# A change to a kernel

A Trainium2 kernel in raw Bass. Each change is traced through the code before it is run; then its result is given, and at the end why.

## The inputs

From the reference program:

~~~python
kernel_name = 'mk_xattn_seq_d2_seqx_r8_ae75f2'
~~~

The reference program's inputs, by name, type and shape:

~~~text
x: float32 [4, 256, 256]
ctx_2048: float32 [4, 256, 256]
mask_1x1xSxS2_fc1: float32 [1, 1, 256, 256]
mask_Bx1xSxS2_ff1: float32 [4, 1, 256, 256]
L0_xattn_ln1_s: float32 [256]
L0_xattn_ln1_b: float32 [256]
L0_xattn_w_qkv: float32 [256, 768]
L0_xattn_b_qkv: float32 [768]
L0_xattn_w_ao: float32 [256, 256]
L0_xattn_b_ao: float32 [256]
L0_xattn_ln2_s: float32 [256]
L0_xattn_ln2_b: float32 [256]
L0_xattn_w_q: float32 [256, 256]
L0_xattn_b_q: float32 [256]
L0_xattn_w_kv: float32 [256, 512]
L0_xattn_b_kv: float32 [512]
L0_xattn_w_co: float32 [256, 256]
L0_xattn_b_co: float32 [256]
L0_xattn_ln3_s: float32 [256]
L0_xattn_ln3_b: float32 [256]
L0_xattn_w1: float32 [256, 1024]
L0_xattn_b1: float32 [1024]
L0_xattn_w2: float32 [1024, 256]
L0_xattn_b2: float32 [256]
L1_xattn_ln1_scale: float32 [256]
L1_xattn_ln1_offset: float32 [256]
L1_xattn_wq1: float32 [256, 2048]
L1_xattn_bq1: float32 [2048]
L1_xattn_wk1: float32 [256, 2048]
L1_xattn_bk1: float32 [2048]
L1_xattn_wv1: float32 [256, 2048]
L1_xattn_bv1: float32 [2048]
L1_xattn_wo1: float32 [2048, 256]
L1_xattn_bo1: float32 [256]
L1_xattn_bias_k1: float32 [1, 1, 16, 128]
L1_xattn_bias_v1: float32 [1, 1, 16, 128]
L1_xattn_ln2_scale: float32 [256]
L1_xattn_ln2_offset: float32 [256]
L1_xattn_wq2: float32 [256, 2048]
L1_xattn_bq2: float32 [2048]
L1_xattn_wk2: float32 [256, 2048]
L1_xattn_bk2: float32 [2048]
L1_xattn_wv2: float32 [256, 2048]
L1_xattn_bv2: float32 [2048]
L1_xattn_wo2: float32 [2048, 256]
L1_xattn_bo2: float32 [256]
L1_xattn_bias_k2: float32 [1, 1, 16, 128]
L1_xattn_bias_v2: float32 [1, 1, 16, 128]
L1_xattn_ln_mlp_scale: float32 [256]
L1_xattn_ln_mlp_offset: float32 [256]
L1_xattn_w_fc1: float32 [256, 1024]
L1_xattn_b_fc1: float32 [1024]
L1_xattn_w_fc2: float32 [1024, 256]
L1_xattn_b_fc2: float32 [256]
~~~

## The kernel

This version passes the check below. Parts that the changes do not touch are left out, as marked.

~~~python
from contextlib import ExitStack
import concourse.bass as bass
import concourse.mybir as mybir
P = 128
B, S, D = 4, 256, 256
TOK = B * S
NT = TOK // P
KD = D // P
QT = S // P
H0, HD0 = 16, 16
H1, HD1 = 16, 128
FF = 1024
NF = FF // P
CH = 512
PAIRS = H1 // 2
PH = 2
STEPS = 2 * B
EPS = 1e-5
MASKED = 10000.0
HG = P // HD0
TURN_LAG, PV_LAG = 3, 4
SP = S + 2
VEC = {}
# ... lines 24 to 30 left out
NVEC = _at
ROWS = ("b_ao", "b_co", "b2", "bo1", "bo2", "b_fc2")
def build(nc, x_in, enc_in, mask_self, mask_cross, consts, vec_in, row_in, w_qkv_in, w_ao_in, w_q_in, w_kv_in,
          w_co_in, w1_in, w2_in, wf1_in, wf2_in, wqk_in, wv_in, wo_in, vb_in, out):
    f32, f32r = mybir.dt.float32, mybir.dt.float32r
    ALU = mybir.AluOpType
    ACT = mybir.ActivationFunctionType
    AX = mybir.AxisListType
    ds = bass.ds
    with ExitStack() as ctx:
        def sb(name, shape, dt=f32):
            return in_turn.enter_context(nc.sbuf_tensor(name, shape, dt))
        def sem(name):
            return ctx.enter_context(nc.semaphore(name))
        in_turn = ctx
        x_acc = sb("x_acc", [P, NT, D])
        encT = sb("encT", [P, KD, TOK], f32)
        encTh = sb("encTh", [P, KD, TOK], f32r)
        encTl = sb("encTl", [P, KD, TOK], f32r)
        const = sb("const", [P, P + HG])
        ident = const[:, 0:P]
        head_rows = [const[:, P + j:P + j + 1] for j in range(HG)]
        vec = sb("vec", [P, NVEC])
        row = sb("row", [1, len(ROWS), D])
        ones = sb("ones", [1, P])
        neg_half = sb("neg_half", [P, NT])
        zeros = sb("zeros", [P, 1])
        stats = sb("stats", [P, NT, 6])
        mean_var = sb("mean_var", [P, NT, 2])
        var_eps = sb("var_eps", [P, NT])
        rstd = sb("rstd", [P, NT])
        xn = sb("xn", [P, NT, D])
        w_up = sb("w_up", [P, KD, FF])
        w_down = sb("w_down", [P, NF, D])
        hT = sb("hT", [P, KD, TOK])
        enc_tok = hT[:, :, :].rearrange("p k (h n) -> p (k h) n", n=D)
        raw_qk = [sb(f"raw_qk{i}", [P, 2, KD, HD1]) for i in range(2)]
        raw_v = sb("raw_v", [P, KD, 2 * HD1])
        raw_o = sb("raw_o", [P, 2, D])
        raw_vb = sb("raw_vb", [P, 2, 2 * HD1])
        bkh = sb("bkh", [P, PH * H1], f32r)
        bkl = sb("bkl", [P, PH * H1], f32r)
        in_turn = ExitStack()
        gelu_h = sb("gelu_h", [P, NF, CH], f32r)
        in_turn.close()
        in_turn = ctx
        ch = sb("ch", [P, 2, TOK], f32r)
        cl = sb("cl", [P, 2, TOK], f32r)
        first = ExitStack()
        in_turn = first
        w_qkv = sb("w_qkv", [P, KD, 3 * D])
        w_ao = sb("w_ao", [P, KD, D])
        w_q = sb("w_q", [P, KD, D])
        w_kv = sb("w_kv", [P, KD, 2 * D])
        w_co = sb("w_co", [P, KD, D])
        hb = sb("hb", [P, KD, S])
        encb = sb("encb", [P, KD, S])
        q0h, q0l = sb("q0h", [P, KD, S], f32r), sb("q0l", [P, KD, S], f32r)
        kxh, kxl = sb("kxh", [P, KD, S], f32r), sb("kxl", [P, KD, S], f32r)
        kph = [sb(f"kph{i}", [P, S], f32r) for i in range(4)]
        kpl = [sb(f"kpl{i}", [P, S], f32r) for i in range(4)]
        v0 = sb("v0", [P, QT, H0, HD0 + P])
        msk_next, msk, pen = sb("msk_next", [P, QT, S]), sb("msk", [P, QT, S]), sb("pen", [P, QT, S])
        tm = [sb(f"tm{i}", [P, QT, S]) for i in range(2)]
        um = [sb(f"um{i}", [P, QT, S]) for i in range(2)]
        umin = sb("umin", [P, 2, QT])
        p0 = [sb(f"p0_{i}", [P, QT, S]) for i in range(2)]
        psum0 = sb("psum0", [P, 4, QT])
        rsum0 = sb("rsum0", [P, 4, QT])
        pn0 = [sb(f"pn0_{i}", [P, QT, S]) for i in range(4)]
        pt0 = [sb(f"pt0_{i}", [P, QT, S]) for i in range(2)]
        ct0 = sb("ct0", [P, KD, S])
        first.close()
        in_turn = ctx
        hTh = sb("hTh", [P, KD, TOK], f32r)
        hTl = sb("hTl", [P, KD, TOK], f32r)
        in_turn = ExitStack()
        w_up_h, w_up_l = sb("w_up_h", [P, KD, FF], f32r), sb("w_up_l", [P, KD, FF], f32r)
        w_down_h, w_down_l = sb("w_down_h", [P, NF, D], f32r), sb("w_down_l", [P, NF, D], f32r)
        gelu_l = sb("gelu_l", [P, NF, CH], f32r)
        gelu = [sb(f"gelu{i}", [P, CH]) for i in range(2)]
        in_turn.close()
        in_turn = ctx
        qh = sb("qh", [P, 2, TOK], f32r)
        ql = sb("ql", [P, 2, TOK], f32r)
# ... lines 116 to 131 left out
        rs = sb("rs", [P, 4, QT])
        pn = [sb(f"pn{i}", [P, QT, S]) for i in range(2)]
        pth = [sb(f"pth{i}", [P, QT, S], f32r) for i in range(2)]
        ptl = [sb(f"ptl{i}", [P, QT, S], f32r) for i in range(2)]
        bank = [ctx.enter_context(nc.psum_tensor(f"bank{i}", [P, CH], f32)) for i in range(8)]
        d_wqkv = sem("d_wqkv")
        d_x0 = sem("d_x0")
        d_x, d_enc, d_const, d_vec, d_row = sem("d_x"), sem("d_enc"), sem("d_const"), sem("d_vec"), sem("d_row")
        d_m, d_w0, d_up = sem("d_m"), sem("d_w0"), sem("d_up")
        d_up2 = sem("d_up2")
        d_qk = [sem("d_qk0"), sem("d_qk1")]
        d_v, d_o, d_vb, d_out = sem("d_v"), sem("d_o"), sem("d_vb"), sem("d_out")
        init = sem("init")
        enc_mm, enc_ev = sem("enc_mm"), sem("enc_ev")
        enc_hi, enc_lo = sem("enc_hi"), sem("enc_lo")
        ln_st, ln_mv, ln_eps, ln_rstd, ln_xn = (sem(n) for n in ("ln_st", "ln_mv", "ln_eps", "ln_rstd", "ln_xn"))
        ln_mm, ln_ev = sem("ln_mm"), sem("ln_ev")
        h_hi, h_lo = sem("h_hi"), sem("h_lo")
        a_encb, a_mask = sem("a_encb"), sem("a_mask")
        a_qmm, a_qev, a_kmm, a_kev, a_vmm, a_vev = (sem(n) for n in ("a_qmm", "a_qev", "a_kmm", "a_kev", "a_vmm", "a_vev"))
        a_kp, a_s, a_t, a_u, a_p, a_rs, a_pn, a_tmm, a_tev, a_pv, a_cev = (sem(n) for n in (
            "a_kp", "a_s", "a_t", "a_u", "a_p", "a_rs", "a_pn", "a_tmm", "a_tev", "a_pv", "a_cev"))
        a_qhi, a_khi = sem("a_qhi"), sem("a_khi")
        a_zero = sem("a_zero")
        a_omm, a_x = sem("a_omm"), sem("a_x")
# ... lines 157 to 165 left out
        PAST = 4
        def start_counts(eng, *signals):
            for signal in signals:
                eng.sem_inc(signal, PAST)
        def col(name, i=0):
            return vec[:, ds(VEC[name] + i, 1)]
        HALF = NT // 2
        def ln_l0(a, b):
            return (a, 2 * a, QT, 2 * b, 0)
        def ln_half(k, half):
            return (2 * B + 2 * k + half, 4 * B + NT * k + HALF * half, HALF, HALF * half, HALF * half)
        def before(a, kind, b):
            return (0, B - 1) if isinstance(a, int) and a == B else (kind, b - 1)
        def group_is_key(i):
            return i % 2 == 0
        def group_head(i):
            return (i % 4) // 2
        def held(eng, reg, value):
            if isinstance(value, int):
                return value
            eng.reg_mov(reg, value)
            return reg
        def all_l0(attention):
            def loop(eng):
                attention(0, 0, 0, True, (0, 1))
                with eng.Fori(1, B - 1) as b:
                    attention(b, 0, b, False, (0, b + 1))
                attention(B - 1, 0, B - 1, False, (1, 0))
                attention(B, 1, 0, False, (1, 1))
                with eng.Fori(1, B - 1) as b:
                    attention(b + B, 1, b, False, (1, b + 1))
                attention(2 * B - 1, 1, B - 1, False, None)
            return loop
        def weight_part(i):
            if i < NF // 2:
                at = slice(i * 2 * P, (i + 1) * 2 * P)
                return tuple(w[:, :, at] for w in (w_up, w_up_h, w_up_l))
            at = slice(2 * i - NF, 2 * i - NF + 2)
            return tuple(w[:, at, :] for w in (w_down, w_down_h, w_down_l))
        block = ctx.enter_context(nc.Block())
        @block.sync
        def _(sp):
            count_reg = sp.alloc_register()
            x_tiles = x_in.rearrange("(t p) d -> p t d", p=P)
            sp.dma_start(x_acc[:, 0:QT, :], x_tiles[:, 0:QT, :]).then_inc(d_x0, 16)
            sp.dma_start(const[:, :], consts).then_inc(d_const, 16)
            sp.dma_start(vec[:, :], vec_in).then_inc(d_vec, 16)
            sp.dma_start(w_qkv[:, :, :], w_qkv_in.rearrange("(k p) n -> p k n", p=P)).then_inc(d_wqkv, 16)
            sp.dma_start(msk_next[:, :, :], mask_self.rearrange("(t p) k -> p t k", p=P)).then_inc(d_m, 16)
            sp.dma_start(row[:, :, :], row_in).then_inc(d_row, 16)
            sp.dma_start(x_acc[:, QT:NT, :], x_tiles[:, QT:NT, :]).then_inc(d_x, 16)
            sp.dma_start(enc_tok, enc_in.rearrange("(t p) d -> p t d", p=P)).then_inc(d_enc, 16)
            for wt, src in ((w_ao, w_ao_in), (w_q, w_q_in), (w_kv, w_kv_in), (w_co, w_co_in)):
                sp.dma_start(wt[:, :, :], src.rearrange("(k p) n -> p k n", p=P)).then_inc(d_w0, 16)
            sp.dma_start(w_up[:, :, :], w1_in.rearrange("(k p) n -> p k n", p=P)).then_inc(d_up, 16)
            sp.dma_start(w_down[:, :, :], w2_in.rearrange("(k p) n -> p k n", p=P)).then_inc(d_up, 16)
            def load_pair(n, first):
                for i in range(2):
                    if not first:
                        sp.wait_ge(w_qk, n * 4 + 2 * i - 2)
                    sp.dma_start(raw_qk[i][:, :, :, :], wqk_in[ds(n * 2 + i, 1)].rearrange(
                        "a p (c k m) -> p (a c) k m", c=2, k=KD)).then_inc(d_qk[i], 16)
                    if i == 0:
# ... lines 229 to 234 left out
                        sp.dma_start(raw_vb[:, :, :], vb_in[ds(n, 1)].rearrange(
                            "a (c m) -> a c m", c=2).to_broadcast([P, 2, 2 * HD1])).then_inc(d_vb, 16)
                if not first:
                    sp.wait_ge(w_o, n * 2)
# ... lines 239 to 260 left out
        def _(pool):
            count_reg = pool.alloc_register()
            other_reg = pool.alloc_register()
            start_counts(pool, v_lo)
            pool.memset(ones[:, :], 1.0).then_inc(init, 1)
            pool.memset(neg_half[:, :], -0.5).then_inc(init, 1)
            pool.memset(zeros[:, :], 0.0).then_inc(init, 1)
            pool.wait_ge(init, 3)
            pool.wait_ge(d_vec, 16)
            pool.tensor_scalar(bkh[:, :], vec[:, VEC["bias_k"]:VEC["bias_k"] + PH * H1], 1.0, 1.0,
                               ALU.mult, ALU.mult).then_inc(init, 1)
            pool.wait_ge(init, 4)
            pool.tensor_tensor(bkl[:, :], vec[:, VEC["bias_k"]:VEC["bias_k"] + PH * H1], bkh[:, :],
                               ALU.subtract).then_inc(init, 1)
            def layer_norm(call):
                c, t0, n, _, at = call
                count = held(pool, count_reg, t0 + n)
                pool.wait_ge(init, 3)
                pool.wait_ge(ln_mv, count)
                pool.tensor_scalar(var_eps[:, at:at + n], mean_var[:, at:at + n, 1], 1.0, EPS, ALU.mult,
                                   ALU.add).then_inc(ln_eps, 1)
                pool.wait_ge(ln_eps, c + 1)
                pool.tensor_tensor(rstd[:, at:at + n], var_eps[:, at:at + n], neg_half[:, 0:n], ALU.pow).then_inc(ln_rstd, 1)
            pool.wait_ge(d_const, 16)
            def key_rows(g, h, unit):
                if h % HG == 0:
                    count = held(pool, count_reg, unit + 1)
                else:
                    count = None
                if isinstance(g, int) and g < 4:
                    used = None
                else:
                    used = held(pool, other_reg, g - 3)
                pool.wait_ge(init, 3)
                if count is not None:
                    pool.wait_ge(a_kev, count)
                if used is not None:
                    pool.wait_ge(a_s, used)
                for dst, src in ((kph, kxh), (kpl, kxl)):
                    pool.tensor_scalar(dst[h % 4][:, :], src[:, h // HG, :], head_rows[h % HG],
                                       -float(HD0) ** -0.5, ALU.mult, ALU.mult).then_inc(a_kp, 1)
            def normalise(g, h):
                count = held(pool, count_reg, g + 1)
                turned = None if isinstance(g, int) and g < 4 else held(pool, other_reg, g - 3)
                pool.wait_ge(init, 3)
                pool.wait_ge(a_rs, count)
                if turned is not None:
                    pool.wait_ge(a_tmm, turned)
                for t in range(QT):
                    pool.tensor_scalar(pn0[h % 4][:, t, :], p0[h % 2][:, t, :], rsum0[:, h % 4, t:t + 1], 1.0,
                                       ALU.mult, ALU.mult).then_inc(a_pn, 1)
            def attention0(a, kind, b, first, next):
                g = a * H0
                if first:
                    layer_norm(ln_l0(0, 0))
                    key_rows(0, 0, 0)
                    key_rows(1, 1, 0)
                for s in range(H0):
                    if s + 2 < H0:
                        key_rows(g + s + 2, s + 2, a * 2 + (s + 2) // HG)
                    elif next is not None:
                        key_rows(g + s + 2, s + 2 - H0, a * 2 + 2)
                    if s >= 1:
                        normalise(g + s - 1, s - 1)
                    elif not first:
                        normalise(g - 1, H0 - 1)
                    if s == 5 and next is not None:
                        layer_norm(ln_l0(a + 1, 0))
                        if next[0] == 1:
                            pool.wait_ge(enc_ev, NT)
                            pool.wait_ge(a_vmm, a * 2 + 2)
                            pool.tensor_copy(encb[:, :, :], encT[:, :, ds(next[1] * S, S)]).then_inc(a_encb, 1)
                    if s == 5 and next is None:
                        layer_norm(ln_half(0, 0))
                if next is None:
                    normalise(g + H0 - 1, H0 - 1)
            all_l0(attention0)(pool)
            def mlp_weights_lo(m, parts):
                for i in parts:
                    raw, hi, lo = weight_part(i)
                    pool.wait_ge(m_whi, NF * m + i + 1)
                    pool.tensor_tensor(lo, raw, hi, ALU.subtract).then_inc(m_wlo, 1)
            mlp_weights_lo(0, range(NF // 2))
            layer_norm(ln_half(0, 1))
            mlp_weights_lo(0, range(NF // 2, NF))
            pool.wait_ge(enc_hi, 1)
            pool.tensor_tensor(encTl[:, :, :], encT[:, :, :], encTh[:, :, :], ALU.subtract).then_inc(enc_lo, 1)
            layer_norm(ln_half(1, 0))
            def split_lo(lo, raw, hi, s):
                pool.tensor_tensor(lo, raw, hi, ALU.subtract).then_inc(s, 1)
            def qk_lo(n, i):
                pool.wait_ge(w_qk, n * 4 + 2 * i + 1)
                split_lo(wqk_l[i][:, :, :, :], raw_qk[i][:, :, :, :], wqk_h[i][:, :, :, :], w_qk)
            def v_lo_(n):
                pool.wait_ge(w_v, n * 2 + 1)
                split_lo(wv_l[:, :, :], raw_v[:, :, :], wv_h[:, :, :], w_v)
            def v_bias_(n):
                pool.wait_ge(d_vb, n * 16 + 16)
                pool.wait_ge(v_t, PAST + n * 4)
                split_lo(v_bias[:, :], raw_vb[:, 0, :], raw_vb[:, 1, :], w_vb)
            def o_lo_(n):
                pool.wait_ge(w_o, n * 2 + 1)
                split_lo(wo_l[:, :, :], raw_o[:, :, :], wo_h[:, :, :], w_o)
            def key_bias(n, c, scores_done):
                count = held(pool, count_reg, PAST + scores_done)
                pool.wait_ge(init, 3)
                pool.wait_ge(s_mm, count)
                for dst, src in ((kh, bkh), (kl, bkl)):
                    pool.tensor_copy(dst[:, :, 2 * c:2 * c + 2, S:SP], src[:, ds(n * 2, 2)].unsqueeze(
                        2).unsqueeze(3).to_broadcast([P, 2, 2, 2])).then_inc(kb, 1)
            def norm(g, s):
                count = held(pool, count_reg, g + 1)
                turned = held(pool, other_reg, PAST + g - 1)
                pool.wait_ge(init, 3)
                pool.wait_ge(t_mm, turned)
                pool.wait_ge(s_rs, count)
                for t in range(QT):
                    pool.tensor_scalar(pn[s % 2][:, t, :], pr[s % 4][:, t, 0:S], rs[:, s % 4, t:t + 1], 1.0,
                                       ALU.mult, ALU.mult).then_inc(s_pn, 1)
            def value_lo(n, j):
                pool.wait_ge(v_hi, n * 4 + j + 1)
                pool.tensor_tensor(vl[:, 2 * j:2 * j + 2, :], vt[j % 2][:, :, :], vh[:, 2 * j:2 * j + 2, :],
                                   ALU.subtract).then_inc(v_lo, 1)
            def pair(n, first, last):
                for s in range(STEPS):
# ... lines 386 to 425 left out
                pair(n0 + (PAIRS - 1), False, True)
                layer_norm(ln_half(ph + 2, 0))
            mlp_weights_lo(1, range(NF // 2))
            layer_norm(ln_half(PH + 1, 1))
            mlp_weights_lo(1, range(NF // 2, NF))
        @block.scalar
        def _(act):
            count_reg = act.alloc_register()
            start_counts(act, s_exp)
            act.wait_ge(init, 3)
            act.activation(v0[:, :, :, HD0:HD0 + P], zeros[:, 0:1].unsqueeze(2).unsqueeze(3).to_broadcast(
                [P, QT, H0, P]), ACT.Copy).then_inc(a_zero, 1)
            act.wait_ge(d_vec, 16)
            def ln_out(call, dst, banks, scale, offset):
                _, t0, n, _, at = call
                for j in range(n // 2):
                    count = held(act, count_reg, t0 // 2 + j + 1)
                    act.wait_ge(d_vec, 16)
                    act.wait_ge(ln_mm, count)
                    for k in range(KD):
                        act.activation(dst[:, k, (at + 2 * j) * P:(at + 2 * j + 2) * P],
                                       bank[banks[j]][:, k * S:(k + 1) * S],
                                       ACT.Identity, bias=offset(k), scale=scale(k)).then_inc(ln_ev, 1)
                    if dst is hT:
                        act.wait_ge(ln_ev, t0 + 2 * j + 2)
                        tokens = slice((at + 2 * j) * P, (at + 2 * j + 2) * P)
                        act.activation(hTh[:, :, tokens], hT[:, :, tokens], ACT.Copy).then_inc(h_hi, 1)
            def queries(unit, kind):
                u, m = unit
                act.wait_ge(a_qmm, u + 1)
                act.activation(q0h[:, m, :], bank[7 - m][:, 0:S], ACT.Identity,
                               bias=col(("bq_s", "bq_c")[kind], m), scale=1.0).then_inc(a_qhi, 1)
            def keys(unit, kind):
                u, m = unit
                act.wait_ge(a_kmm, u + 1)
                act.activation(kxh[:, m, :], bank[6 + m][:, 0:S], ACT.Identity,
                               bias=col(("bk_s", "bk_c")[kind], m), scale=1.0).then_inc(a_khi, 1)
            def vals(unit):
                u, m = unit
                act.wait_ge(a_vmm, u + 1)
                for t in range(QT):
                    act.activation(v0[:, t, m * HG:(m + 1) * HG, 0:HD0], bank[7 - m][:, t * P:(t + 1) * P].rearrange(
                        "p (h d) -> p h d", h=HG), ACT.Copy).then_inc(a_vev, 1)
            def context(unit, kind):
                u, m = unit
                act.wait_ge(a_pv, u * HG + HG)
                act.activation(ct0[:, m, :], bank[4 + m][:, 0:S], ACT.Identity,
                               bias=col(("bv_s", "bv_c")[kind], m), scale=1.0).then_inc(a_cev, 1)
            def attention0(a, kind, b, first, next):
                g = a * H0
                def normed(a, kind):
                    names = (("ln1_s", "ln1_b"), ("ln2_s", "ln2_b"))[kind]
                    ln_out(ln_l0(a, 0), hb, (6,), lambda k: col(names[0], k), lambda k: col(names[1], k))
                def pt(g, h):
                    act.wait_ge(a_tmm, g + 1)
                    if not (isinstance(g, int) and g < 2):
                        act.wait_ge(a_pv, g - 1)
                    act.activation(pt0[h % 2][:, :, :], bank[2 + h % 2][:, :], ACT.Copy).then_inc(a_tev, 1)
                if first:
                    normed(0, 0)
                    queries((0, 0), 0)
                    keys((0, 0), 0)
                    vals((0, 0))
                for s in range(H0):
                    if s >= TURN_LAG or not first:
                        pt(g + s - TURN_LAG, (s - TURN_LAG) % H0)
                    act.wait_ge(a_u, (g + s) * 2 + 2)
                    if not (isinstance(g, int) and g + s < 2):
                        act.wait_ge(a_pn, (g + s) * 2 - 2)
                    for t in range(QT):
                        act.activation(p0[s % 2][:, t, :], um[s % 2][:, t, :], ACT.Exp, bias=umin[:, s % 2, t:t + 1],
                                       scale=-1.0, accum_out=psum0[:, s % 4, t:t + 1]).then_inc(a_p, 1)
                    if first and s < NT // 2:
                        act.wait_ge(enc_mm, s + 1)
                        for k in range(KD):
                            act.activation(encT[:, k, 2 * s * P:(2 * s + 2) * P], bank[5][:, k * S:(k + 1) * S],
                                           ACT.Copy).then_inc(enc_ev, 1)
                    if s == 1:
                        queries((a * 2 + 1, 1), kind)
                    if s == 2:
                        keys((a * 2 + 1, 1), kind)
                    if s == 4:
                        vals((a * 2 + 1, 1))
                        if not first:
                            context((a * 2 - 1, 1), before(a, kind, b)[0])
                    if s == 7 and next is not None:
                        normed(a + 1, next[0])
                    if s == 9 and next is not None:
                        queries((a * 2 + 2, 0), next[0])
                    if s == 10 and next is not None:
                        keys((a * 2 + 2, 0), next[0])
                    if s == 12:
                        context((a * 2, 0), kind)
                        if next is not None:
                            vals((a * 2 + 2, 0))
                if next is None:
                    for s in range(TURN_LAG):
                        pt(g + H0 + s - TURN_LAG, H0 + s - TURN_LAG)
                    context((a * 2 + 1, 1), kind)
            all_l0(attention0)(act)
            def mlp(call, m, func, scale, offset, bias):
                for i in range(NF):
                    if i == NF // 2:
                        ln_out(ln_half(call, 0), hT, (6, 7), scale, offset)
                    raw, hi, _ = weight_part(i)
                    act.activation(hi, raw, ACT.Copy).then_inc(m_whi, 1)
                for c in range(TOK // CH):
                    if c == 1:
# ... lines 534 to 549 left out
            def proj_hi(n, i, turn=None, bk=6):
                grp, head = n * 8 + (i if turn is None else turn), n * 2 + group_head(i)
                hh, c = group_head(i), i // 4
                count = held(act, count_reg, PAST + grp + 1)
                act.wait_ge(d_vec, 16)
                act.wait_ge(g_mm, count)
                if group_is_key(i):
                    act.activation(kh[:, hh, 2 * c:2 * c + 2, 0:S], bank[bk][:, :].rearrange(
                        "p (b s) -> p b s", b=2), ACT.Identity, bias=col("bk", head), scale=1.0).then_inc(g_hi, 1)
                else:
                    act.activation(qh[:, hh, c * CH:(c + 1) * CH], bank[bk][:, :], ACT.Identity,
                                   bias=col("bq", head), scale=1.0).then_inc(g_hi, 1)
            def split_hi(hi, raw, loaded, count, s):
                act.wait_ge(loaded, count)
                act.activation(hi, raw, ACT.Copy).then_inc(s, 1)
            def v_weights(n):
                act.wait_ge(v_mm, PAST + n * 4)
                split_hi(wv_h[:, :, :], raw_v[:, :, :], d_v, n * 16 + 16, w_v)
            def o_weights(n):
                act.wait_ge(o_mm, PAST + n * 4)
                split_hi(wo_h[:, :, :], raw_o[:, :, :], d_o, n * 16 + 16, w_o)
            def qk_weights(n, i, groups_done):
                act.wait_ge(g_mm, PAST + groups_done)
                split_hi(wqk_h[i][:, :, :, :], raw_qk[i][:, :, :, :], d_qk[i], n * 16 + 16, w_qk)
            def value_hi(n, j):
                act.wait_ge(v_t, PAST + n * 4 + j + 1)
                act.activation(vh[:, 2 * j:2 * j + 2, :], vt[j % 2][:, :, :], ACT.Copy).then_inc(v_hi, 1)
            def pt_hi(g, s):
                act.wait_ge(t_mm, PAST + g + 1)
                act.activation(pth[s % 2][:, :, :], bank[4][:, :], ACT.Copy).then_inc(t_hi, 1)
            def ctx_hi(g, s, n):
                hh, b = s % 2, s // 2
                count = held(act, count_reg, PAST + g + 1)
                act.wait_ge(d_vec, 16)
                act.wait_ge(pv_mm, count)
                act.activation(ch[:, hh, b * S:(b + 1) * S], bank[5][:, 0:S], ACT.Identity,
                               bias=col("bias_v", n * 2 + hh), scale=1.0).then_inc(c_hi, 1)
            def exps(g, s):
                act.wait_ge(s_nm, g + 1)
                for t in range(QT):
                    act.activation(pr[s % 4][:, t, :], bank[2 * (s % 2) + t][:, 0:S + 1], ACT.Exp,
                                   bias=nm[:, s % 4, t:t + 1], scale=float(HD1) ** -0.5,
                                   accum_out=sums[:, s % 4, t:t + 1]).then_inc(s_exp, 1)
            def normed_half(ph, half):
                call = ln_half(ph + 1, half)
                ln_out(call, hT, ((2, 3), (7, 5))[half], lambda k: col("lnx_s", ph * 2 + k),
                       lambda k: col("lnx_b", ph * 2 + k))
# ... lines 597 to 659 left out
        def _(dve):
# ... lines 661 to 663 left out
            def ln_stats(call):
                c, t0, n, x0, at = call
                for t in range(n):
                    dve.bn_stats(stats[:, at + t, :], x_acc[:, ds(x0 + t, 1), :].rearrange(
                        "p a d -> p (a d)")).then_inc(ln_st, 1)
                for t in range(n):
                    count = held(dve, count_reg, t0 + t + 1)
                    dve.wait_ge(d_x0, 16)
                    dve.wait_ge(ln_st, count)
                    dve.bn_aggr(mean_var[:, at + t, :], stats[:, at + t, :]).then_inc(ln_mv, 1)
            def ln_rows(call):
                c, t0, n, x0, at = call
                dve.wait_ge(ln_rstd, c + 1)
                if not (isinstance(c, int) and c == 0):
                    dve.wait_ge(ln_mm, t0 // 2 if n == QT or (isinstance(c, int) and c == 2 * B) else
                                (t0 - HALF) // 2)
                for t in range(n):
                    dve.tensor_scalar(xn[:, at + t, :], x_acc[:, ds(x0 + t, 1), :].rearrange("p a d -> p (a d)"),
                                      mean_var[:, at + t, 0:1], rstd[:, at + t:at + t + 1], ALU.subtract,
                                      ALU.mult).then_inc(ln_xn, 1)
            def layer_norm(call):
                ln_stats(call)
                ln_rows(call)
            def queries(unit, kind):
                u, m = unit
                dve.wait_ge(a_qhi, u + 1)
                dve.scalar_tensor_tensor(out=q0l[:, m, :], in0=bank[7 - m][:, 0:S], scalar=col(("bq_s", "bq_c")[kind], m),
                                         in1=q0h[:, m, :], op0=ALU.add, op1=ALU.subtract).then_inc(a_qev, 1)
            def keys(unit, kind):
                u, m = unit
                dve.wait_ge(a_khi, u + 1)
                dve.scalar_tensor_tensor(out=kxl[:, m, :], in0=bank[6 + m][:, 0:S], scalar=col(("bk_s", "bk_c")[kind], m),
                                         in1=kxh[:, m, :], op0=ALU.add, op1=ALU.subtract).then_inc(a_kev, 1)
            def take_mask(i, a):
                if i > 0:
                    loaded = held(dve, count_reg, i * 16 + 16)
                    used = held(dve, other_reg, a * (2 * H0))
                    dve.wait_ge(d_x, 16)
                    dve.wait_ge(a_u, used)
                    dve.wait_ge(d_m, loaded)
                else:
                    dve.wait_ge(d_m, 16)
                dve.tensor_copy(msk[:, :, :], msk_next[:, :, :]).then_inc(a_mask, 1)
                dve.tensor_scalar(pen[:, :, :], msk_next[:, :, :], -MASKED, MASKED, ALU.mult,
                                  ALU.add).then_inc(a_mask, 1)
                dve.wait_ge(a_mask, i * 2 + 2)
            def add_out0(a, b):
                dve.wait_ge(a_omm, a + 1)
                xs = x_acc[:, ds(b * QT, QT), :]
                dve.tensor_tensor(xs, xs, bank[7][:, :].rearrange("p (t d) -> p t d", t=QT), ALU.add).then_inc(a_x, 1)
            def row_sums(g, h):
                dve.wait_ge(a_p, g * 2 + 2)
                dve.reciprocal(rsum0[:, h % 4, :], psum0[:, h % 4, :]).then_inc(a_rs, 1)
            def attention0(a, kind, b, first, next):
                if first:
                    layer_norm(ln_l0(0, 0))
                    queries((0, 0), 0)
                    keys((0, 0), 0)
                    take_mask(0, 0)
                elif kind == 1:
                    take_mask(b + 1, a)
                for s in range(H0):
                    g = a * H0 + s
                    if s == 2:
                        queries((a * 2 + 1, 1), kind)
                    if s == 3:
                        keys((a * 2 + 1, 1), kind)
                    if s == 10 and next is not None:
                        queries((a * 2 + 2, 0), next[0])
                    if s == 11 and next is not None:
                        keys((a * 2 + 2, 0), next[0])
                    dve.wait_ge(a_s, g + 1)
                    dve.tensor_tensor(tm[s % 2][:, :, :].rearrange("p t k -> p (t k)"), bank[s % 2][:, :],
                                      msk[:, :, :].rearrange("p t k -> p (t k)"), ALU.mult).then_inc(a_t, 1)
                    count = held(dve, count_reg, g + 1)
                    used = None if isinstance(g, int) and g < 2 else held(dve, other_reg, g * 2 - 2)
                    dve.wait_ge(a_mask, 2)
                    if used is not None:
                        dve.wait_ge(a_p, used)
                    dve.wait_ge(a_t, count)
                    for t in range(QT):
                        dve.tensor_tensor_reduce(um[s % 2][:, t, :], tm[s % 2][:, t, :], pen[:, t, :], 1.0,
                                                 3.0e38, ALU.add, ALU.min, umin[:, s % 2, t:t + 1]).then_inc(a_u, 1)
                    if s >= 1 or not first:
                        row_sums(g - 1, (s - 1) % H0)
                    if s == 4 and first:
                        dve.wait_ge(d_x, 16)
                    if s == 4 and next is not None:
                        if next[0] == 1:
                            count = held(dve, count_reg, a - 2)
                            dve.wait_ge(d_x, 16)
                            dve.wait_ge(a_x, count)
                        ln_stats(ln_l0(a + 1, next[1]))
                    if s == 6 and next is not None:
                        ln_rows(ln_l0(a + 1, next[1]))
                    if s == 4 and next is None:
                        dve.wait_ge(a_x, a - 1)
                        ln_stats(ln_half(0, 0))
                    if s == 6 and next is None:
                        ln_rows(ln_half(0, 0))
                    if s == 7 and not first:
                        add_out0(a - 1, before(a, kind, b)[1])
                if next is None:
                    row_sums(a * H0 + H0 - 1, H0 - 1)
                    add_out0(a, b)
                    dve.wait_ge(a_x, a + 1)
# ... lines 770 to 773 left out
            def hT_lo(call, half):
                for j in range(2):
                    dve.wait_ge(h_hi, 4 * call + 2 * half + j + 1)
                    at = slice((2 * half + j) * S, (2 * half + j + 1) * S)
                    dve.tensor_tensor(hTl[:, :, at], hT[:, :, at], hTh[:, :, at], ALU.subtract).then_inc(h_lo, 1)
            def mlp(call, m):
                ln_stats(ln_half(call, 1))
# ... lines 781 to 783 left out
                for c in range(TOK // CH):
                    for f in range(NF):
# ... lines 786 to 791 left out
                        dve.tensor_tensor(gelu_l[:, f, :], gelu[f % 2][:, :], gelu_h[:, f, :],
                                          ALU.subtract).then_inc(m_glo, 1)
                    if c == 0:
                        hT_lo(call, 1)
                    for j in range(2):
# ... lines 797 to 799 left out
                        dve.tensor_tensor(xs, xs, bank[4 + j][:, :].rearrange("p (t d) -> p t d", t=2),
                                          ALU.add).then_inc(m_x, 1)
                    if c == 0 and m == 0:
                        dve.wait_ge(m_x, 2)
# ... lines 804 to 806 left out
            def proj_lo(n, i, turn=None, bk=6):
                head, hh, c = n * 2 + group_head(i), group_head(i), i // 4
                dve.wait_ge(g_hi, n * 8 + (i if turn is None else turn) + 1)
                if group_is_key(i):
                    dve.scalar_tensor_tensor(out=kl[:, hh, 2 * c:2 * c + 2, 0:S],
                                             in0=bank[bk][:, :].rearrange("p (b s) -> p b s", b=2),
                                             scalar=col("bk", head), in1=kh[:, hh, 2 * c:2 * c + 2, 0:S],
                                             op0=ALU.add, op1=ALU.subtract).then_inc(g_lo, 1)
                else:
                    dve.scalar_tensor_tensor(out=ql[:, hh, c * CH:(c + 1) * CH], in0=bank[bk][:, :],
                                             scalar=col("bq", head), in1=qh[:, hh, c * CH:(c + 1) * CH],
                                             op0=ALU.add, op1=ALU.subtract).then_inc(g_lo, 1)
            def pt_lo(g, s):
                dve.wait_ge(t_hi, g + 1)
                dve.tensor_tensor(ptl[s % 2][:, :, :].rearrange("p t k -> p (t k)"), bank[4][:, :],
                                  pth[s % 2][:, :, :].rearrange("p t k -> p (t k)"), ALU.subtract).then_inc(t_lo, 1)
            def ctx_lo(g, s, n):
                hh, b = s % 2, s // 2
                dve.wait_ge(c_hi, g + 1)
                dve.scalar_tensor_tensor(out=cl[:, hh, b * S:(b + 1) * S], in0=bank[5][:, 0:S],
                                         scalar=col("bias_v", n * 2 + hh), in1=ch[:, hh, b * S:(b + 1) * S],
                                         op0=ALU.add, op1=ALU.subtract).then_inc(c_lo, 1)
            def row_max(g, s):
                dve.wait_ge(s_mm, PAST + g + 1)
                for t in range(QT):
                    dve.tensor_reduce(mx[:, s % 4, t:t + 1], bank[2 * (s % 2) + t][:, 0:S + 1], AX.X,
                                      ALU.max).then_inc(s_max, 1)
                dve.wait_ge(s_max, g * 2 + 2)
                dve.tensor_scalar(nm[:, s % 4, :], mx[:, s % 4, :], -float(HD1) ** -0.5, None,
                                  ALU.mult).then_inc(s_nm, 1)
            def row_recip(g, s):
                dve.wait_ge(s_exp, PAST + g * 2 + 2)
                dve.reciprocal(rs[:, s % 4, :], sums[:, s % 4, :]).then_inc(s_rs, 1)
            def values(n, j):
                dve.wait_ge(w_vb, n + 1)
                dve.wait_ge(v_lo, PAST + n * 4 + j - 1)
                dve.wait_ge(v_mm, PAST + n * 4 + j + 1)
                dve.tensor_tensor(vt[j % 2][:, :, :], bank[7][:, :].rearrange("p (t m) -> p t m", t=2),
                                  v_bias[:, :].unsqueeze(1).to_broadcast([P, 2, 2 * HD1]), ALU.add).then_inc(v_t, 1)
            def add_out(n, j):
                dve.wait_ge(o_mm, PAST + n * 4 + j + 1)
                xs = x_acc[:, 2 * j:2 * j + 2, :]
                dve.tensor_tensor(xs, xs, bank[7][:, :].rearrange("p (t d) -> p t d", t=2),
                                  ALU.add).then_inc(o_x, 1)
            def pair(n, first, last, ph=None):
                for s in range(STEPS):
# ... lines 853 to 913 left out
        def _(pe):
# ... lines 915 to 917 left out
            pe.wait_ge(d_const, 16)
            def mm3(dst, lh, ll, rh, rl, start, stop):
                pe.matmul(dst, lh, rh, start=start, stop=False)
                pe.matmul(dst, ll, rh, start=False, stop=False)
                return pe.matmul(dst, lh, rl, start=False, stop=stop)
            def transposes(src, j, bk, signal):
                for k in range(KD):
                    for t in range(2):
                        last = pe.transpose(bank[bk][:, k * S + t * P:k * S + (t + 1) * P],
                                            src[:, 2 * j + t, k * P:(k + 1) * P], ident)
                last.then_inc(signal, 1)
            def layer_norm(call, banks):
                _, t0, n, _, at = call
                for j in range(n // 2):
                    pe.wait_ge(ln_xn, t0 + 2 * j + 2)
                    transposes(xn, at // 2 + j, banks[j], ln_mm)
            def mm_bias(dst, r, first=True):
                pe.matmul(dst, ones[0:1, :], row[0:1, ds(r, 1), :].rearrange("p a d -> p (a d)"),
                          start=first, stop=False)
            def source(kind):
                return ((w_qkv, D, 2 * D, hb), (w_kv, 0, D, encb))[kind]
            def queries(unit, kind):
                u, m = unit
                wq = (w_qkv, w_q)[kind]
                for k in range(KD):
                    last = pe.matmul(bank[7 - m][:, 0:S], wq[:, k, m * P:(m + 1) * P], hb[:, k, :],
                                     start=(k == 0), stop=(k == KD - 1))
                last.then_inc(a_qmm, 1)
            def keys(unit, kind):
                u, m = unit
                w, koff, _, src = source(kind)
                for k in range(KD):
                    last = pe.matmul(bank[6 + m][:, 0:S], w[:, k, koff + m * P:koff + (m + 1) * P], src[:, k, :],
                                     start=(k == 0), stop=(k == KD - 1))
                last.then_inc(a_kmm, 1)
            def vals(unit, kind):
                u, m = unit
                w, _, voff, src = source(kind)
                for t in range(QT):
                    for k in range(KD):
                        last = pe.matmul(bank[7 - m][:, t * P:(t + 1) * P], src[:, k, t * P:(t + 1) * P],
                                         w[:, k, voff + m * P:voff + (m + 1) * P], start=(k == 0), stop=(k == KD - 1))
                last.then_inc(a_vmm, 1)
            def scores0(a, s):
                g = a * H0 + s
                if s % HG == 0:
                    pe.wait_ge(a_qev, a * 2 + s // HG + 1)
                pe.wait_ge(a_kp, g * 2 + 2)
                if not (isinstance(g, int) and g < 2):
                    pe.wait_ge(a_t, g - 1)
                for t in range(QT):
                    last = mm3(bank[s % 2][:, t * S:(t + 1) * S], q0h[:, s // HG, t * P:(t + 1) * P],
                               q0l[:, s // HG, t * P:(t + 1) * P], kph[s % 4][:, :], kpl[s % 4][:, :], True, True)
                last.then_inc(a_s, 1)
            def turn0(g, h):
                pe.wait_ge(a_pn, g * 2 + 2)
                if not (isinstance(g, int) and g < 2):
                    pe.wait_ge(a_tev, g - 1)
                for kt in range(QT):
                    for t in range(QT):
                        last = pe.transpose(bank[2 + h % 2][:, kt * S + t * P:kt * S + (t + 1) * P],
                                            pn0[h % 4][:, t, kt * P:(kt + 1) * P], ident)
                last.then_inc(a_tmm, 1)
            def pv0(a, h):
                g, m, j = a * H0 + h, h // HG, h % HG
                if j == 0:
                    pe.wait_ge(a_vev, a * 4 + 2 * m + 2)
                    if not (isinstance(a, int) and a == 0):
                        pe.wait_ge(a_cev, a * 2 + m - 1)
                pe.wait_ge(a_tev, g + 1)
                at = h * (HD0 + P) - j * HD0
                for kt in range(QT):
                    last = pe.matmul(bank[4 + m][:, 0:S],
                                     v0[:, kt, :, :].rearrange("p h d -> p (h d)")[:, at:at + P],
                                     pt0[h % 2][:, kt, :], start=(j == 0 and kt == 0),
                                     stop=(j == HG - 1 and kt == QT - 1))
                last.then_inc(a_pv, 1)
            def out0(a, kind, t):
                if t == 0:
                    pe.wait_ge(a_cev, a * 2 + 2)
                    if not (isinstance(a, int) and a == 0):
                        pe.wait_ge(a_x, a)
                mm_bias(bank[7][:, t * D:(t + 1) * D], kind)
                for k in range(KD):
                    last = pe.matmul(bank[7][:, t * D:(t + 1) * D], ct0[:, k, t * P:(t + 1) * P],
                                     (w_ao, w_co)[kind][:, k, :], start=False, stop=(k == KD - 1))
                if t == QT - 1:
                    last.then_inc(a_omm, 1)
            def attention0(a, kind, b, first, next):
                if first:
                    layer_norm(ln_l0(0, 0), (6,))
                    pe.wait_ge(ln_ev, 2)
                    pe.wait_ge(d_wqkv, 16)
                    queries((0, 0), 0)
                    keys((0, 0), 0)
                    pe.wait_ge(a_qev, 1)
                    vals((0, 0), 0)
                for s in range(H0):
                    if isinstance(a, int) and a == 0 and s == 4:
                        pe.wait_ge(d_w0, 4 * 16)
                    scores0(a, s)
                    if s >= TURN_LAG:
                        turn0(a * H0 + s - TURN_LAG, s - TURN_LAG)
                    elif not first:
                        turn0(a * H0 + s - TURN_LAG, s - TURN_LAG + H0)
                    if s >= PV_LAG:
                        pv0(a, s - PV_LAG)
                    elif not first:
                        pv0(a - 1, s - PV_LAG + H0)
                    if first and s < NT // 2:
                        if s == 0:
                            pe.wait_ge(d_enc, 16)
                        else:
# ... lines 1031 to 1055 left out
                                pe.wait_ge(a_encb, a - (B - 2))
                            keys((a * 2 + 2, 0), next[0])
                        if s == 12:
                            pe.wait_ge(a_qev, a * 2 + 3)
                            vals((a * 2 + 2, 0), next[0])
                if next is None:
                    for s in range(H0, H0 + PV_LAG):
                        if s - TURN_LAG < H0:
                            turn0(a * H0 + s - TURN_LAG, s - TURN_LAG)
                        pv0(a, s - PV_LAG)
                    for t in range(QT):
                        out0(a, kind, t)
            pe.wait_ge(d_row, 16)
            pe.wait_ge(init, 3)
            pe.wait_ge(a_zero, 1)
            all_l0(attention0)(pe)
            def mlp(call, m, bias_row):
                layer_norm(ln_half(call, 0), (6, 7))
                for c in range(TOK // CH):
                    pe.wait_ge(h_lo, 4 * call + 2 * c + 2)
                    for f in range(NF):
                        n = (2 * m + c) * NF + f
                        if c > 0 or f >= 4:
                            pe.wait_ge(m_gelu, n - 3)
                        if c == 0 and f % 2 == 0:
# ... lines 1081 to 1105 left out
            def proj(n, i, bk=6):
                hh, c, w = group_head(i), i // 4, int(group_is_key(i))
                src_h, src_l = ((hTh, hTl), (encTh, encTl))[w]
                for k in range(KD):
                    last = mm3(bank[bk][:, :], wqk_h[hh][:, w, k, :], wqk_l[hh][:, w, k, :],
                               src_h[:, k, c * CH:(c + 1) * CH], src_l[:, k, c * CH:(c + 1) * CH],
                               k == 0, k == KD - 1)
                last.then_inc(g_mm, 1)
            def scores(g, s):
                hh, b = s % 2, s // 2
                pe.wait_ge(s_exp, PAST + g * 2 - 2)
                for t in range(QT):
                    at = b * S + t * P
                    last = mm3(bank[2 * (s % 2) + t][:, 0:SP], qh[:, hh, at:at + P], ql[:, hh, at:at + P],
                               kh[:, hh, b, :], kl[:, hh, b, :], True, True)
                last.then_inc(s_mm, 1)
            def turn(g, s):
                pe.wait_ge(t_lo, PAST + g)
                pe.wait_ge(s_pn, g * 2 + 2)
                for kt in range(QT):
                    for t in range(QT):
                        last = pe.transpose(bank[4][:, kt * S + t * P:kt * S + (t + 1) * P],
                                            pn[s % 2][:, t, kt * P:(kt + 1) * P], ident)
                last.then_inc(t_mm, 1)
            def pv(g, s, n):
                hh, b = s % 2, s // 2
                pe.wait_ge(t_lo, PAST + g + 1)
                if hh == 0:
                    pe.wait_ge(v_lo, PAST + n * 4 + b + 1)
                pe.wait_ge(c_lo, PAST + g)
                for kt in range(QT):
                    last = mm3(bank[5][:, 0:S], vh[:, 2 * b + kt, hh * P:(hh + 1) * P],
                               vl[:, 2 * b + kt, hh * P:(hh + 1) * P], pth[s % 2][:, kt, :], ptl[s % 2][:, kt, :],
                               kt == 0, kt == QT - 1)
                last.then_inc(pv_mm, 1)
            def values(n, j, free, count):
                pe.wait_ge(free, PAST + count)
                for t in range(2):
                    at = (2 * j + t) * P
                    for k in range(KD):
                        last = mm3(bank[7][:, t * S:(t + 1) * S], encTh[:, k, at:at + P],
                                   encTl[:, k, at:at + P], wv_h[:, k, :], wv_l[:, k, :], k == 0, k == KD - 1)
                last.then_inc(v_mm, 1)
            def attn_out(n, j, free, count, bias_row=None):
                context = held(pe, count_reg, PAST + n * STEPS + 2 * j + 2)
                out = held(pe, other_reg, PAST + count)
                pe.wait_ge(d_row, 16)
                pe.wait_ge(free, out)
                pe.wait_ge(c_lo, context)
# ... lines 1155 to 1254 left out
def kernel(**inputs):
# ... lines 1256 to 1262 left out
    def cols(v):
        return v.reshape(-1, P).T
# ... lines 1265 to 1277 left out
    row = _np.stack([L0["b_ao"], L0["b_co"], L0["b2"], L1["bo1"], L1["bo2"], L1["b_fc2"]])[None]
    rows_of = _np.arange(P)[:, None] // HD0 == _np.arange(HG)[None]
    consts = _np.concatenate([_np.eye(P), rows_of], axis=1).astype(_np.float32)
    def heads(w):
        return w.reshape(KD, P, H1, HD1).transpose(2, 1, 0, 3)
# ... lines 1283 to 1300 left out
    for name, v in feeds.items():
        v = _np.ascontiguousarray(v)
        arrays[f"in_{name}"] = v
        args.append(nc.dram_tensor(f"in_{name}", v.shape, _mybir.dt.from_np(v.dtype), kind="ExternalInput").ap())
    out = nc.dram_tensor("out_x", (TOK, D), _mybir.dt.float32, kind="ExternalOutput").ap()
# ... lines 1306 to 1309 left out
~~~

## The check

Each version is built for the chip and then run in the instruction-level simulator with its race detector on. The run must end, and the outputs must be finite and agree with the reference within bounds. A version can fail by a data race, a semaphore race, a deadlock, NaN or inf, wrong values, a read of memory that it has not written, or a refusal by the build. The simulator fills memory that was never written with NaN and refuses most reads of bytes that still belong to an earlier tile.

## Change 1, to the kernel above

~~~diff
--- before.py
+++ after.py
@@ -51,8 +51,9 @@
         ident = const[:, 0:P]
         head_rows = [const[:, P + j:P + j + 1] for j in range(HG)]
         vec = sb("vec", [P, NVEC])
-        row = sb("row", [1, len(ROWS), D])
-        ones = sb("ones", [1, P])
+        row_hi_lo = sb("row_hi_lo", [2, len(ROWS), D], f32r)
+        ones = sb("ones", [2, P])
+        ones_r = sb("ones_r", [2, P], f32r)
         neg_half = sb("neg_half", [P, NT])
         zeros = sb("zeros", [P, 1])
         stats = sb("stats", [P, NT, 6])
@@ -73,11 +74,16 @@
         in_turn = ExitStack()
         gelu_h = sb("gelu_h", [P, NF, CH], f32r)
         in_turn.close()
+        in_turn = ExitStack()
+        row = sb("row", [2, len(ROWS), D])
+        row_h = sb("row_h", [2, len(ROWS), D], f32r)
+        in_turn.close()
         in_turn = ctx
         ch = sb("ch", [P, 2, TOK], f32r)
         cl = sb("cl", [P, 2, TOK], f32r)
         first = ExitStack()
         in_turn = first
+        row_top = sb("row_top", [2, len(ROWS), D])
         w_qkv = sb("w_qkv", [P, KD, 3 * D])
         w_ao = sb("w_ao", [P, KD, D])
         w_q = sb("w_q", [P, KD, D])
@@ -141,6 +147,7 @@
         d_up2 = sem("d_up2")
         d_qk = [sem("d_qk0"), sem("d_qk1")]
         d_v, d_o, d_vb, d_out = sem("d_v"), sem("d_o"), sem("d_vb"), sem("d_out")
+        b_ones, b_hi, b_lo, b_top, b_rows = (sem(n) for n in ("b_ones", "b_hi", "b_lo", "b_top", "b_rows"))
         init = sem("init")
         enc_mm, enc_ev = sem("enc_mm"), sem("enc_ev")
         enc_hi, enc_lo = sem("enc_hi"), sem("enc_lo")
@@ -210,9 +217,9 @@
             sp.dma_start(x_acc[:, 0:QT, :], x_tiles[:, 0:QT, :]).then_inc(d_x0, 16)
             sp.dma_start(const[:, :], consts).then_inc(d_const, 16)
             sp.dma_start(vec[:, :], vec_in).then_inc(d_vec, 16)
+            sp.dma_start(row[:, :, :], row_in.to_broadcast([2, len(ROWS), D])).then_inc(d_row, 16)
             sp.dma_start(w_qkv[:, :, :], w_qkv_in.rearrange("(k p) n -> p k n", p=P)).then_inc(d_wqkv, 16)
             sp.dma_start(msk_next[:, :, :], mask_self.rearrange("(t p) k -> p t k", p=P)).then_inc(d_m, 16)
-            sp.dma_start(row[:, :, :], row_in).then_inc(d_row, 16)
             sp.dma_start(x_acc[:, QT:NT, :], x_tiles[:, QT:NT, :]).then_inc(d_x, 16)
             sp.dma_start(enc_tok, enc_in.rearrange("(t p) d -> p t d", p=P)).then_inc(d_enc, 16)
             for wt, src in ((w_ao, w_ao_in), (w_q, w_q_in), (w_kv, w_kv_in), (w_co, w_co_in)):
@@ -313,6 +320,9 @@
                 g = a * H0
                 if first:
                     layer_norm(ln_l0(0, 0))
+                    pool.wait_ge(b_hi, 1)
+                    pool.tensor_scalar(row_top[:, :, :], row_h[:, :, :], ident[0:2, 0:1], 1.0, ALU.mult,
+                                       ALU.mult).then_inc(b_top, 1)
                     key_rows(0, 0, 0)
                     key_rows(1, 1, 0)
                 for s in range(H0):
@@ -435,6 +445,9 @@
             act.wait_ge(init, 3)
             act.activation(v0[:, :, :, HD0:HD0 + P], zeros[:, 0:1].unsqueeze(2).unsqueeze(3).to_broadcast(
                 [P, QT, H0, P]), ACT.Copy).then_inc(a_zero, 1)
+            act.activation(ones_r[:, :], ones[:, :], ACT.Copy).then_inc(b_ones, 1)
+            act.wait_ge(d_row, 16)
+            act.activation(row_h[:, :, :], row[:, :, :], ACT.Copy).then_inc(b_hi, 1)
             act.wait_ge(d_vec, 16)
             def ln_out(call, dst, banks, scale, offset):
                 _, t0, n, _, at = call
@@ -717,6 +730,12 @@
             def attention0(a, kind, b, first, next):
                 if first:
                     layer_norm(ln_l0(0, 0))
+                    dve.wait_ge(b_hi, 1)
+                    dve.tensor_tensor(row[:, :, :], row[:, :, :], row_h[:, :, :], ALU.subtract).then_inc(b_lo, 1)
+                    dve.wait_ge(b_lo, 1)
+                    dve.wait_ge(b_top, 1)
+                    dve.scalar_tensor_tensor(out=row_hi_lo[:, :, :], in0=row[:, :, :], scalar=ident[0:2, 1:2],
+                                             in1=row_top[:, :, :], op0=ALU.mult, op1=ALU.add).then_inc(b_rows, 1)
                     queries((0, 0), 0)
                     keys((0, 0), 0)
                     take_mask(0, 0)
@@ -932,7 +951,7 @@
                     pe.wait_ge(ln_xn, t0 + 2 * j + 2)
                     transposes(xn, at // 2 + j, banks[j], ln_mm)
             def mm_bias(dst, r, first=True):
-                pe.matmul(dst, ones[0:1, :], row[0:1, ds(r, 1), :].rearrange("p a d -> p (a d)"),
+                pe.matmul(dst, ones_r[:, :], row_hi_lo[:, ds(r, 1), :].rearrange("p a d -> p (a d)"),
                           start=first, stop=False)
             def source(kind):
                 return ((w_qkv, D, 2 * D, hb), (w_kv, 0, D, encb))[kind]
@@ -1015,6 +1034,8 @@
                 for s in range(H0):
                     if isinstance(a, int) and a == 0 and s == 4:
                         pe.wait_ge(d_w0, 4 * 16)
+                        pe.wait_ge(b_ones, 1)
+                        pe.wait_ge(b_rows, 1)
                     scores0(a, s)
                     if s >= TURN_LAG:
                         turn0(a * H0 + s - TURN_LAG, s - TURN_LAG)
@@ -1065,7 +1086,6 @@
                         pv0(a, s - PV_LAG)
                     for t in range(QT):
                         out0(a, kind, t)
-            pe.wait_ge(d_row, 16)
             pe.wait_ge(init, 3)
             pe.wait_ge(a_zero, 1)
             all_l0(attention0)(pe)
~~~

### Trace

1. Diff, hunk by hunk.
 - `row` leaves the permanent area; `row_hi_lo` [2,6,256] f32r, `ones` [2,P] and `ones_r` [2,P] f32r are there instead.
 - `row` and `row_h` go into a scope closed before `ch`/`cl`.
 - `row_top` [2,6,256] becomes the first tensor of `first`, ahead of `w_qkv`.
 - New semaphores: `b_ones`, `b_hi`, `b_lo`, `b_top`, `b_rows`.
 - SP loads `row` earlier, broadcast to two partitions, `d_row` +16.
 - Pool writes `row_top` from `row_h` and `ident[0:2, 0:1]`.
 - ACT writes `ones_r` and `row_h`.
 - DVE subtracts in place in `row`, then writes `row_hi_lo`.
 - PE `mm_bias` uses `ones_r` and `row_hi_lo`; waits on `b_ones` and `b_rows` appear at a=0, s=4; the early `d_row` wait goes.

2. Permanent area. The old `row` took 6*256*4 = 6144 bytes per partition, and `row_hi_lo` takes the same. `ones_r` adds 512. A two-partition tensor still reserves its bytes on all partitions. Growth outside `first` is 512 bytes, and `first` grows by 6144. A rough sum of the printed tensors up to the end of `first` is below 200 KiB, against about 208 KiB usable, so the build is not threatened by what is printed.

3. The closed scope for `row`/`row_h`. It starts where `gelu_h` and `ch` start: `row` at 0-6144, `row_h` at 6144-12288, inside `gelu_h` (16384 bytes) and over `ch` and `cl` (8192 each). Is anything there written early? `gelu_h` belongs to `mlp`, and `ch`/`cl` to layer 1. The last readers of `row`/`row_h` are Pool (`b_top`) and DVE (`b_rows`). DVE waits on `b_top`, PE waits on `b_rows` at s=4, and every later PE result that ACT awaits, such as `a_pv`, lies behind it. That overlap is ordered.

4. Values. `ident[0:2, 0:1]` is [1,0], so `row_top` is the high part on partition 0 and 0 on partition 1. `ident[0:2, 1:2]` is [0,1], so `row_hi_lo` = low*[0,1] + `row_top`: high on partition 0, low on partition 1. A K=2 matmul with ones adds high and low. Arithmetic is right. Both operands are f32r, each written as f32r by ACT or DVE. Pool and DVE touch SBUF only, and all the operands start at partition 0.

5. Order of the new instructions. ACT waits `init` 3 before reading `ones`, and `d_row` 16 before reading `row`. Pool has waited `d_const` 16 and waits `b_hi` 1. DVE waits `b_hi` 1, does the subtraction, waits its own `b_lo` 1, then `b_top` 1. DVE gets `ident` ordered through `b_top`. Can it cycle? Pool's preceding `layer_norm` needs `ln_mv`, which DVE issues before `ln_rows`; ACT's `b_hi` needs only SP and `init`. No cycle. PE first calls `mm_bias` in `out0` for a=0, after s=4, so `b_ones` and `b_rows` come first. `attn_out` keeps its own `d_row` wait. Nothing else hangs on the removed line in what is printed.

6. `row_top` shifts every later tensor of `first` by 6144, while `first.close()` makes `hTh` start at the same base. Old offsets: `w_qkv` 0-6144, `w_ao` -8192, `w_q` -10240, `w_kv` -14336, `w_co` 14336-16384, `hb` -18432, `encb` -20480, `q0h`/`q0l` -24576, `kxh`/`kxl` -28672. New offsets: `row_top` 0-6144, `w_qkv` -12288, `w_ao` -14336, `w_q` -16384, `w_kv` -20480, `w_co` 20480-22528, `hb` -24576, `encb` -26624, `q0h`/`q0l` -30720, `kxh`/`kxl` -34816, `kph` -38912, `kpl` -43008, `v0` -61440.

 Later tenants, unmoved: `hTh` 0-8192, `hTl` 8192-16384, `w_up_h` 16384-24576, `w_up_l` 24576-32768, `w_down_h` -40960, `w_down_l` -49152, `gelu_l` -65536.

7. Which tenants are new neighbours? `w_up_h` used to lie on `hb`, `encb`, `q0h`, `q0l`; it now lies on `w_kv`, `w_co` and `hb`. `w_co` used to lie under `hTl`, which DVE writes behind `h_hi`, after its own final `add_out0` and `dve.wait_ge(a_x, a + 1)`. The first writer over `w_co` is now ACT.

8. Does ACT's write wait for the last read of `w_co`? ACT's final layer-0 step, a=7, is `context((a * 2 + 1, 1), kind)`: wait `a_pv` 15*8+8 = 128, write `ct0`, increment `a_cev` to 16. Then `mlp` begins: `raw, hi, _ = weight_part(i)` and `act.activation(hi, raw, ACT.Copy).then_inc(m_whi, 1)`, with no wait inside the loop before i = 4. Part 0 is `w_up_h[:, :, 0:256]`: bytes 16384-17408 and 20480-21504. Part 1 adds 21504-22528. Those second runs are all of `w_co`, k=0 then k=1.

9. The reader: PE `out0(7, 1, t)` waits `pe.wait_ge(a_cev, a * 2 + 2)` = 16, then reads `(w_ao, w_co)[kind][:, k, :]` = `w_co` for t = 0, 1. It is released by the same ACT instruction that precedes the copy. So four bias-and-projection groups on PE and ACT's copies into the same bytes start together. The signal for the end of the read is `a_omm` 8, awaited by DVE in `add_out0`; ACT awaits neither it nor `a_x` in the printed lines. `d_up` concerns the loads only. The ACT call site of `mlp` is in left-out lines 534 to 549, which could hold a wait; the printed lines show none. The old layout needed none, since `hb`, `encb` and `q0h` were last read before `a_pv` 128.

10. Remaining overlaps. `w_kv` under `w_up_h`: last `vals` precedes the final `a_pv`, ordered. `w_up_l` over `encb`, `q0h`/`q0l` and part of `kxh`: Pool waits `m_whi`, behind `a_pv` 128. `w_down_h` parts come after `ln_out`'s `ln_mm` wait. `hTh` over `row_top` and `w_qkv` comes late, behind the same wait.

11. Weighing. The bias split itself traces clean in value, order and operands. The shift makes `w_up_h` parts 0 and 1 share bytes with `w_co` while PE's last `out0` reads it, with no printed semaphore between. An unordered write against a read is met first; wrong values would only follow from it. The forecast is a data race, with the unseen call site as the only doubt.

Verdict before the run: it fails with a data race (chance of passing: 12 in 100).

### Result

The version read memory that it had not written, or went out of bounds.

~~~text
RuntimeError: Attempt to read data for sbuf tensor w_co (id: 42) accessed memory that's potentially conflicting with
  - w_up_h (line 42, 
~~~

## Trying a fix

Steps 8 and 9 found it: `w_up_h` overwrites `w_co` while `out0(7, 1, t)` may still read it. In the message, id 42 belongs to `w_co` and line 42 to `w_up_h`, where the text is cut. `row_top` must stop shifting its neighbours, so it moves behind `ct0`.

~~~diff
--- before.py
+++ after.py
@@ -84,5 +84,4 @@
         first = ExitStack()
         in_turn = first
-        row_top = sb("row_top", [2, len(ROWS), D])
         w_qkv = sb("w_qkv", [P, KD, 3 * D])
         w_ao = sb("w_ao", [P, KD, D])
@@ -107,4 +106,5 @@
         pt0 = [sb(f"pt0_{i}", [P, QT, S]) for i in range(2)]
         ct0 = sb("ct0", [P, KD, S])
+        row_top = sb("row_top", [2, len(ROWS), D])
         first.close()
         in_turn = ctx
~~~

With `row_top` last, `w_co` returns to bytes 14336 to 16384 of `first`, under `hTl`, and `w_up_h` lies on tensors last read earlier. The end of `first` stays where the failing build had it. `row_top` is dead after `b_rows`, which PE awaits at s=4. A left-out tensor written early over the tail, or a hidden fault in the bias split, is the remaining risk, and it looks small. Chance of passing: 88 in 100.

The patched version passed the check.

The pass confirms that the new placement removes the refused read; the patched version was not run on a chip. The patch cures the fault and adds no wait. It keeps the whole bias split, and `first` stays 6144 bytes longer than before the change. Making ACT wait for `a_omm` 8 before part 0 of `w_up_h` would order the copy after the last read in the shifted layout too; that was not run. No run tested the new waits alone.

## Why change 1 failed

A later tenant may be written only after the last use of the earlier one, read or write, has ended. Before the change, `hTl` over `w_co` met this: DVE writes it after its last `add_out0`, which waits for `a_omm`. A chip could meet this fault too: the Trainium skill's architecture page calls unsynced access by independent engines a real hazard, and here weights could be overwritten before PE has read them (not run).

The trace in hindsight. Steps 6 to 9 reached the true pair of tensors. Step 11 went wrong: it took "unordered" to mean that the report would be a data race, without asking which access the simulator meets first. The check's text names a refused read of bytes that still belong to an earlier tile; the message shows the same kind of refusal for an old tensor's read of bytes that a newer tensor has taken. The printed order favours that. After `a_cev` 16 ACT goes straight to the copy of part 0, unless a left-out line holds it. PE first runs `mm_bias(bank[7][:, t * D:(t + 1) * D], kind)` and comes back to `w_co` for `t` = 1. So a write to the new tenant ahead of a read of the old one was the likely event.

Step 9 miscounts the reader: `out0` for `t` = 0 and 1 is two bias-and-projection groups, each one bias matmul and two reads of `w_co`, not four groups. The pair it found does not depend on that count. Step 10 has a false detail: `kxh` then lies at 30720-32768, so `w_up_l` at 24576-32768 covers all of it, not part. The ordering found there still holds. The trace named no second fault, and the patched version showed none.

To carry over. When a tensor is inserted ahead of others in a scope whose space is reused later, recompute every old and new tenant and find what orders each new pair. If the new tenant's write is likely to come before the old tenant's last read in the simulated run, this checker can refuse the read as another tile's bytes instead of reporting a data race.
